# Attention phase: transposed query tiles taken out of PSUM by the vector engine instead of the scalar engine, with the scores' start condition adapted

A Trainium2 kernel in raw Bass, reviewed for correctness before it was run.

## The reference

~~~python
import numpy as np
import jax
import jax.numpy as jnp
def _softmax(x, axis=-1):
    return jax.nn.softmax(x, axis=axis)
def _gelu(x):
    return jax.nn.gelu(x, approximate=True)
def _silu(x):
    return jax.nn.silu(x)
def _sigmoid(x):
    return jax.nn.sigmoid(x)
def _layernorm(x, axis=-1, eps=1e-05):
    m = jnp.mean(x, axis=axis, keepdims=True)
    v = jnp.var(x, axis=axis, keepdims=True)
    return (x - m) / jnp.sqrt(v + eps)
def _scatter_add(tgt, idx, src, axis=0):
    return tgt.at[idx].add(src)
def _segment_sum(src, seg, n):
    return jax.ops.segment_sum(src, seg, n)
kernel_name = 'mk_metaformer_d1_conv_nchw384_r2_16ce35'
def setup_inputs(seed: int=0):
    np.random.seed(seed)
    _w = jnp.asarray
    def _rec_inputs():
        import jax
        import jax.numpy as jnp
        _gk = jax.random.key(seed)
        x = -0.0001538 + 1 * jax.random.normal(jax.random.fold_in(_gk, 1), (16, 192, 32, 32), jnp.float32)
        return x
    x = _rec_inputs()
    def _L0_conv_setup():
        import jax, jax.numpy as jnp
        import numpy as np
        NUM_HEADS = 8
        EPS = 1e-12
        def _l2norm(t):
            n = jnp.sqrt(jnp.sum(t * t, axis=-1, keepdims=True))
            return t / jnp.maximum(n, EPS)
        key = jax.random.key(seed)
        ks = jax.random.split(key, 4)
        B, C, H, W = (16, 192, 32, 32)
        x = jax.random.normal(ks[0], (B, C, H, W), dtype=jnp.float32)
        temperature = jnp.ones((NUM_HEADS, 1, 1), dtype=jnp.float32)
        qkv_w = jax.random.normal(ks[1], (3 * C, C), dtype=jnp.float32) * (1.0 / np.sqrt(C))
        qkv_b = jnp.zeros((3 * C,), dtype=jnp.float32)
        proj_w = jax.random.normal(ks[2], (C, C), dtype=jnp.float32) * (1.0 / np.sqrt(C))
        proj_b = jnp.zeros((C,), dtype=jnp.float32)
        return {'x': x, 'temperature': temperature, 'qkv_w': qkv_w, 'qkv_b': qkv_b, 'proj_w': proj_w, 'proj_b': proj_b}
    _L0_conv_all = _L0_conv_setup()
    _L0_conv_in = {k: v for k, v in _L0_conv_all.items() if k in ('temperature', 'qkv_w', 'qkv_b', 'proj_w', 'proj_b')}
    del _L0_conv_all
    def _L0_ffn_setup():
        import jax, jax.numpy as jnp
        import numpy as np
        NUM_EXPERTS = 4
        TOP_K = 2
        DIM = 192
        HID = 4 * DIM
        key = jax.random.key(seed)
        ks = jax.random.split(key, 5)
        B, S = (16, 1024)
        scale_in = 1.0 / np.sqrt(DIM)
        scale_hid = 1.0 / np.sqrt(HID)
        return {'x': jax.random.normal(ks[0], (B, S, DIM), dtype=jnp.float32), 'gate_w': jax.random.normal(ks[1], (DIM, NUM_EXPERTS), dtype=jnp.float32) * scale_in, 'gate_b': jnp.zeros((NUM_EXPERTS,), dtype=jnp.float32), 'w1': jax.random.normal(ks[2], (NUM_EXPERTS, DIM, HID), dtype=jnp.float32) * scale_in, 'b1': jnp.zeros((NUM_EXPERTS, HID), dtype=jnp.float32), 'w2': jax.random.normal(ks[3], (NUM_EXPERTS, HID, DIM), dtype=jnp.float32) * scale_hid, 'b2': jnp.zeros((NUM_EXPERTS, DIM), dtype=jnp.float32)}
    _L0_ffn_all = _L0_ffn_setup()
    _L0_ffn_in = {k: v for k, v in _L0_ffn_all.items() if k in ('gate_w', 'gate_b', 'w1', 'b1', 'w2', 'b2')}
    del _L0_ffn_all
    return {'x': x, 'L0_conv_temperature': _L0_conv_in['temperature'], 'L0_conv_qkv_w': _L0_conv_in['qkv_w'], 'L0_conv_qkv_b': _L0_conv_in['qkv_b'], 'L0_conv_proj_w': _L0_conv_in['proj_w'], 'L0_conv_proj_b': _L0_conv_in['proj_b'], 'L0_ffn_gate_w': _L0_ffn_in['gate_w'], 'L0_ffn_gate_b': _L0_ffn_in['gate_b'], 'L0_ffn_w1': _L0_ffn_in['w1'], 'L0_ffn_b1': _L0_ffn_in['b1'], 'L0_ffn_w2': _L0_ffn_in['w2'], 'L0_ffn_b2': _L0_ffn_in['b2']}
def reference(x, L0_conv_temperature, L0_conv_qkv_w, L0_conv_qkv_b, L0_conv_proj_w, L0_conv_proj_b, L0_ffn_gate_w, L0_ffn_gate_b, L0_ffn_w1, L0_ffn_b1, L0_ffn_w2, L0_ffn_b2):
    import jax
    import jax.numpy as jnp
    def _L0_conv_ref(x, temperature, qkv_w, qkv_b, proj_w, proj_b):
        import jax, jax.numpy as jnp
        import numpy as np
        NUM_HEADS = 8
        EPS = 1e-12
        def _l2norm(t):
            n = jnp.sqrt(jnp.sum(t * t, axis=-1, keepdims=True))
            return t / jnp.maximum(n, EPS)
        B, C, H, W = x.shape
        nH = NUM_HEADS
        hd = C // nH
        N = H * W
        x_flat = x.reshape(B, C, N).transpose(0, 2, 1)
        qkv = x_flat @ qkv_w.T + qkv_b
        qkv = qkv.reshape(B, N, 3, nH, hd).transpose(2, 0, 3, 1, 4)
        q, k, v = (qkv[0], qkv[1], qkv[2])
        q = _l2norm(q)
        k = _l2norm(k)
        attn = jnp.einsum('bhnd,bhmd->bhnm', q, k) * temperature
        attn = jax.nn.softmax(attn, axis=-1)
        out = jnp.einsum('bhnm,bhmd->bhnd', attn, v)
        out = out.transpose(0, 2, 1, 3).reshape(B, N, C)
        out = out @ proj_w.T + proj_b
        return out.transpose(0, 2, 1).reshape(B, C, H, W)
    def _L0_ffn_ref(x, gate_w, gate_b, w1, b1, w2, b2):
        import jax, jax.numpy as jnp
        import numpy as np
        NUM_EXPERTS = 4
        TOP_K = 2
        DIM = 192
        HID = 4 * DIM
        scores = jnp.einsum('bsd,de->bse', x, gate_w) + gate_b
        probs = jax.nn.softmax(scores, axis=-1)
        topk_vals, topk_idx = jax.lax.top_k(probs, TOP_K)
        mask = jnp.sum(jax.nn.one_hot(topk_idx, NUM_EXPERTS, dtype=probs.dtype), axis=-2)
        masked = probs * mask
        masked = masked / (jnp.sum(masked, axis=-1, keepdims=True) + 1e-09)
        h = jax.nn.gelu(jnp.einsum('bsd,edh->ebsh', x, w1) + b1[:, None, None, :], approximate=False)
        y = jnp.einsum('ebsh,ehd->ebsd', h, w2) + b2[:, None, None, :]
        out = jnp.einsum('bse,ebsd->bsd', masked, y)
        return out
    def _gn(v, G=32, eps=1e-05):
        B_, C_, H_, W_ = v.shape
        g = v.reshape(B_, G, C_ // G, H_, W_)
        m = jnp.mean(g, axis=(2, 3, 4), keepdims=True)
        s = jnp.var(g, axis=(2, 3, 4), keepdims=True)
        return ((g - m) / jnp.sqrt(s + eps)).reshape(v.shape)
    def _ln_c(v, eps=1e-06):
        m = jnp.mean(v, axis=1, keepdims=True)
        s = jnp.var(v, axis=1, keepdims=True)
        return (v - m) / jnp.sqrt(s + eps)
    def _ln_t(v, eps=1e-05):
        m = jnp.mean(v, axis=-1, keepdims=True)
        s = jnp.var(v, axis=-1, keepdims=True)
        return (v - m) / jnp.sqrt(s + eps)
    def _to_tokens(v):
        B_, C_, H_, W_ = v.shape
        return v.reshape(B_, C_, H_ * W_).transpose(0, 2, 1)
    def _from_tokens(t, like):
        B_, C_, H_, W_ = like.shape
        return t.transpose(0, 2, 1).reshape(B_, C_, H_, W_)
    x = x + _L0_conv_ref(_ln_c(x), L0_conv_temperature, L0_conv_qkv_w, L0_conv_qkv_b, L0_conv_proj_w, L0_conv_proj_b)
    t = _to_tokens(x)
    t = t + _L0_ffn_ref(_ln_t(t), L0_ffn_gate_w, L0_ffn_gate_b, L0_ffn_w1, L0_ffn_b1, L0_ffn_w2, L0_ffn_b2)
    x = _from_tokens(t, x)
    return x
_drawn_inputs = setup_inputs
def setup_inputs(seed=0):
    import zlib
    import numpy as np
    out = dict(_drawn_inputs(seed))
    spreads = {'L0_conv_temperature': (1.0, 0.2),
     'L0_conv_qkv_b': (0.0, 0.1),
     'L0_conv_proj_b': (0.0, 0.1),
     'L0_ffn_gate_b': (0.0, 0.1),
     'L0_ffn_b1': (0.0, 0.1),
     'L0_ffn_b2': (0.0, 0.1)}
    factors = {}
    for name, (base, spread) in spreads.items():
        noise = np.random.default_rng([zlib.crc32(name.encode()), seed]).standard_normal(out[name].shape)
        drawn = base * np.exp(spread * noise) if base else spread * noise
        out[name] = jnp.asarray(drawn.astype(out[name].dtype))
    for name, factor in factors.items():
        out[name] = (out[name] * factor).astype(out[name].dtype)
    return out
~~~

## The kernel before

This version passed the check below.

Parts that the change does not touch are left out, as marked.

~~~python
from contextlib import ExitStack
import concourse.bass as bass
from concourse import mybir
F32 = mybir.dt.float32
F16 = mybir.dt.float16
I32 = mybir.dt.int32
ALU = mybir.AluOpType
ACT = mybir.ActivationFunctionType
AX = mybir.AxisListType
B, C, NTOK = 16, 192, 1024
NH, HD = 8, 24
P = 128
HC = C // 2
NT = NTOK // P
HALF = 512
QKV = 3 * C
QCOLS = QKV // 2
NE, HID = 4, 4 * C
NK = HID // P
WSCALE = 64.0
EXP_RANGE = 60.0
KROWS = 4 * HD
GH = NH // 2
UNITS = NH * NT
PRING = 8
QRING = 2
LN1_EPS, LN2_EPS, NORM_EPS = 1e-6, 1e-5, 1e-12
MAGIC = 1597463007.0
PRODUCTS = [(0, 0, P), (1, 1, P), (2, 2, P), (0, 3, P), (1, 4, 64)]
class Steps:
    def __init__(self, eng, sem, base=0):
        self.eng, self.sem, self.base, self.n = eng, sem, base, 0
    def mark(self, ins):
        ins.then_inc(self.sem, 1)
        self.n += 1
        return self.n
    def wait(self, n):
        self.eng.wait_ge(self.sem, self.base + n)
    def now(self, ins):
        self.wait(self.mark(ins))
def rsqrt(eng, steps, v, y, t, part):
    if part == 0:
        rsqrt_guess(eng, steps, v, y, t)
    steps.now(eng.scalar_tensor_tensor(t, y, -0.5, y, ALU.mult, ALU.mult))
    steps.now(eng.tensor_tensor(t, t, v, ALU.mult))
    steps.now(eng.scalar_tensor_tensor(y, t, 1.5, y, ALU.add, ALU.mult))
def rsqrt_guess(eng, steps, v, y, t):
    steps.now(eng.tensor_scalar(t.bitcast(I32), v.bitcast(I32), 1, None, ALU.logical_shift_right))
    steps.now(eng.tensor_scalar(y.bitcast(I32), t.bitcast(I32), -1.0, MAGIC, ALU.mult, ALU.add))
def mean_and_var(eng, steps, stats, mean, var, t, eps, done=None):
    steps.mark(eng.tensor_tensor(mean, stats[:, :, 1], stats[:, :, 4], ALU.add))
    steps.mark(eng.tensor_tensor(t, stats[:, :, 1], stats[:, :, 4], ALU.subtract))
    steps.now(eng.tensor_tensor(var, stats[:, :, 2], stats[:, :, 5], ALU.add))
    steps.mark(eng.tensor_scalar(mean, mean, 0.5, 0.0, ALU.mult, ALU.add))
    steps.mark(eng.tensor_scalar(t, t, 0.5, 0.0, ALU.mult, ALU.add))
    steps.now(eng.tensor_scalar(var, var, 1.0 / C, eps, ALU.mult, ALU.add))
    steps.now(eng.tensor_tensor(t, t, t, ALU.mult))
    last = eng.tensor_tensor(var, var, t, ALU.add)
    if done is None:
        steps.now(last)
    else:
        last.then_inc(done, 1)
def post_order():
    out = []
    for r in range(NT + 2):
        out += [(k, r - lag) for lag, k in enumerate("abc") if 0 <= r - lag < NT]
    return out
ROUND0, ROUND = 13, 5
POST_SLOTS = [(1, 3, 4), (1, 3, 4)] + [(3, 4)] * (NT - 1)
def unit_jobs():
    post = iter(post_order())
    jobs = {u: [("x", u)] for u in range(NT)}
    jobs.update({u: [next(post)] for u in range(NT, ROUND0 - 1)})
    jobs[ROUND0 - 1] = [("n", 0)]
    for r in range(NT + 2):
        u = ROUND0 + ROUND * r
        jobs.update({u + v: [] for v in range(ROUND)})
        if r < NT:
            jobs[u].append(("u", r))
            jobs[u + 1].append(("v", r))
        if r >= 2:
            jobs[u].append(("q", r - 2))
            jobs[u + 2].append(("k", r - 2))
        if r + 1 < NT:
            jobs[u + 2].append(("n", r + 1))
        for v in POST_SLOTS[r] if r <= NT else ():
            jobs[u + v].append(next(post))
    assert next(post, None) is None and jobs[ROUND0 + ROUND * (NT + 1) + 2][-1] == ("k", NT - 1)
    return jobs
JOBS = unit_jobs()
ON_SCALAR = "qkn"
PRE_STEPS = 63
POST_STEPS = 8
def has_pre(img):
    return not isinstance(img, int) or img + 1 < B
def has_post(img):
    return not isinstance(img, int) or img >= 1
def jobs_at(img, u):
    return [(k, t) for k, t in JOBS.get(u, []) if (has_post(img) if k in "abc" else has_pre(img))]
def jobs_of(img):
    return [j for u in range(UNITS) for j in jobs_at(img, u)]
def count(jobs, scalar=None):
    return sum(scalar is None or (k in ON_SCALAR) == scalar for k, _ in jobs)
def jobs_before(img, scalar=None):
    if isinstance(img, int) and img <= 1 or isinstance(img, int) and img == B:
        return sum(count(jobs_of(i), scalar) for i in range(-1, img))
    return jobs_before(1, scalar) + count(jobs_of(2), scalar) * (img - 1)
def attention_phase(nc, ctx, x, temp, qkv_w, qkv_b, proj_w, proj_b, x1_tokens):
    def sb(name, shape, dt=F32):
        return ctx.enter_context(nc.sbuf_tensor(name, shape, dt))
    def sem(name):
        return ctx.enter_context(nc.semaphore(name))
    x_img = x.rearrange("b (k c) h w -> b c k (h w)", k=2)
    x1_img = x1_tokens.rearrange("(b t p) c -> b p t c", p=P, t=NT)
    ident = sb("ident", [P, P])
    ident16 = sb("ident16", [P, P], F16)
    w_qkv = sb("w_qkv", [P, 5, QKV], F16)
    w_proj = sb("w_proj", [HC, 2, C])
    bias_qkv = sb("bias_qkv", [P, QKV])
    bias_proj = sb("bias_proj", [P, C])
    temps = sb("temps", [P, NH])
    shift = sb("shift", [P, 2, NH])
    x_in = sb("x_in", [HC, 2, NTOK])
    x_tok = sb("x_tok", [P, NT, C])
    x_res = sb("x_res", [P, 2, NT, C])
    stats = sb("stats", [P, NT, 6])
    mean = sb("mean", [P, NT])
    var = sb("var", [P, NT])
    rstd = sb("rstd", [P, NT])
    tmp8 = sb("tmp8", [P, NT])
    xn = sb("xn", [P, C])
    xn_split = sb("xn_split", [P, 2, 2 * C], F16)
    xn_t = sb("xn_t", [P, 2, 3, P], F16)
    qk = sb("qk", [P, NT, 2 * NH, HD])
    qk_sq = sb("qk_sq", [P, 2 * NH, HD])
    sumsq = sb("sumsq", [P, NT, 2 * NH])
    inv_norm = sb("inv_norm", [P, NT, 2 * NH])
    minus_half = sb("minus_half", [P, 2 * NH])
    qk_split = sb("qk_split", [P, QRING, 2 * NH, 4, HD], F16)
    v_aug = sb("v_aug", [P, 2, NT, NH, 32])
    stacks = sb("stacks", [KROWS, 2, 2, NH, NTOK], F16)
    probs = sb("probs", [P, PRING, NTOK])
    o_sb = sb("o_sb", [P, 2, 2, NTOK])
    o_norm = sb("o_norm", [P, 2, C])
    o_rec = sb("o_rec", [P, NH])
    o_t = sb("o_t", [HC, 2, 2, P])
    x1 = sb("x1", [P, NT, C])
    flat = probs[:, :, :].rearrange("p r n -> p (r n)")
    w_src = flat[0:HC, 0:6 * 2 * C].rearrange("p (j c) -> p j c", j=6)
    p_src = flat[0:HC, 2304:2304 + 2 * C].rearrange("p (j c) -> p j c", j=2)
    w_f32 = flat[:, 3072:3072 + 3 * QKV].rearrange("p (s n) -> p s n", s=3)
    ps_s = ctx.enter_context(nc.psum_tensor("ps_s", [P, 2, 2, HALF], F32))
    ps_o = ctx.enter_context(nc.psum_tensor("ps_o", [P, 2, HALF], F32))
    ps_m = ctx.enter_context(nc.psum_tensor("ps_m", [P, 2, HALF], F32))
    s_const = sem("s_const")
    s_zero = sem("s_zero")
    s_x1_free = sem("s_x1_free")
    s_wload = sem("s_wload")
    s_bload = sem("s_bload")
    s_wt = sem("s_wt")
    s_wt_free = sem("s_wt_free")
    s_setup = sem("s_setup")
    with nc.Block() as block:
        @block.sync
        def _(sp):
            wv = qkv_w.rearrange("(j r) c -> r j c", r=HC)
            sp.dma_start(w_src[:, :, 0:C], wv).then_inc(s_wload, 16)
            sp.dma_start(w_src[:, :, C:2 * C], wv).then_inc(s_wload, 16)
            sp.dma_start(p_src, proj_w.rearrange("(j r) c -> r j c", r=HC)).then_inc(s_wload, 16)
            sp.dma_start(bias_qkv[:, :], qkv_b.rearrange("(a n) -> a n", a=1).to_broadcast([P, QKV])).then_inc(s_bload, 16)
            sp.dma_start(bias_proj[:, :], proj_b.rearrange("(a n) -> a n", a=1).to_broadcast([P, C])).then_inc(s_bload, 16)
            sp.dma_start(temps[:, :], temp.rearrange("h a b -> (a b) h").to_broadcast([P, NH])).then_inc(s_bload, 16)
        @block.gpsimd
        def _(pool):
            pool.memset(ident[:, :], 0.0).then_inc(s_zero, 1)
            pool.memset(ident16[:, :], 0.0).then_inc(s_zero, 1)
            pool.wait_ge(s_zero, 2)
            for m in (ident, ident16):
                pool.affine_select(out=m[:, :], in_=m[:, :], compare_op=ALU.not_equal, fill=1.0, base=0,
                                   pattern=[[-1, P]], channel_multiplier=1).then_inc(s_const, 1)
            own = Steps(pool, s_const, 2)
            own.now(pool.memset(v_aug[:, :, :, :, HD:HD + 1], 1.0))
            own.now(pool.memset(v_aug[:, :, :, :, HD + 1:32], 0.0))
            pool.memset(x1[:, 0, 0:1], 0.0).then_inc(s_x1_free, 16)
        @block.tensor
        def _(pe):
            pe.wait_ge(s_const, 1)
            pe.wait_ge(s_wload, 48)
            n = 0
            for s, lo in ((0, 0), (1, P), (2, 64)):
                for j in range(6):
                    if n >= 2:
                        pe.wait_ge(s_wt_free, n - 1)
                    pe.transpose(ps_m[:, n % 2, 0:HC], w_src[:, j, lo:lo + P], ident[0:HC, 0:HC]).then_inc(s_wt, 1)
                    n += 1
            for k in range(2):
                for j in range(2):
                    pe.wait_ge(s_wt_free, n - 1)
                    pe.transpose(ps_m[0:HC, n % 2, 0:HC], p_src[:, j, k * HC:(k + 1) * HC],
                                 ident[0:HC, 0:HC]).then_inc(s_wt, 1)
                    n += 1
        @block.vector
        def _(dve):
            st = Steps(dve, s_setup)
            n = 0
            for s in range(3):
                for j in range(6):
                    dve.wait_ge(s_wt, n + 1)
                    dve.tensor_scalar(w_f32[:, s, j * HC:(j + 1) * HC], ps_m[:, n % 2, 0:HC], WSCALE, None,
                                      ALU.mult).then_inc(s_wt_free, 1)
                    n += 1
            for k in range(2):
                for j in range(2):
                    dve.wait_ge(s_wt, n + 1)
                    dve.tensor_copy(w_proj[:, k, j * HC:(j + 1) * HC],
                                    ps_m[0:HC, n % 2, 0:HC]).then_inc(s_wt_free, 1)
                    n += 1
            dve.wait_ge(s_wt_free, n)
            st.now(dve.tensor_copy(w_qkv[:, 0:3, :], w_f32))
            st.now(dve.tensor_tensor(w_qkv[:, 3, :], w_f32[:, 0, :], w_qkv[:, 0, :], ALU.subtract))
            st.now(dve.tensor_tensor(w_qkv[0:64, 4, :], w_f32[0:64, 1, :], w_qkv[0:64, 1, :], ALU.subtract))
            dve.wait_ge(s_bload, 48)
            st.now(dve.memset(minus_half[:, :], -0.5))
            st.now(dve.tensor_scalar(shift[:, 0, :], temps[:, :], -1.0, None, ALU.mult))
            st.now(dve.tensor_tensor(shift[:, 1, :], shift[:, 0, :], temps[:, :], ALU.max))
            st.now(dve.tensor_scalar(shift[:, 0, :], shift[:, 1, :], -EXP_RANGE, 0.0, ALU.add, ALU.max))
            st.now(dve.tensor_scalar(shift[:, 1, :], shift[:, 0, :], -1.0, None, ALU.mult))
    s_x = sem("s_x")
    s_job = sem("s_job")
    s_job_done = sem("s_job_done")
    s_job_act = sem("s_job_act")
    s_xn = sem("s_xn")
    s_qk = sem("s_qk")
    s_scores = sem("s_scores")
    s_probs = sem("s_probs")
    s_pv = sem("s_pv")
    s_o = sem("s_o")
    s_pre = sem("s_pre")
    s_var = sem("s_var")
    s_rstd = sem("s_rstd")
    s_res = sem("s_res")
    s_sumsq = sem("s_sumsq")
    s_inv = sem("s_inv")
    s_post = sem("s_post")
    def wait_taken(eng, img, job):
        n = job if isinstance(job, int) else jobs_of(img).index(job)
        if n < 0:
            img, n = img - 1, n + len(jobs_of(img - 1))
        scalar = jobs_of(img)[n][0] in ON_SCALAR
        eng.wait_ge(s_job_act if scalar else s_job_done,
                    jobs_before(img, scalar) + count(jobs_of(img)[:n + 1], scalar))
    def sp_image(sp, img):
        if not isinstance(img, int) or img + 2 < B:
            sp.wait_ge(s_job, jobs_before(img) + jobs_of(img).index(("x", NT - 1)) + 1)
            nxt = img + 2 if isinstance(img, int) else (img + 2) % B
            sp.dma_start(x_in[:, :, :], x_img[nxt]).then_inc(s_x, 16)
        if has_post(img):
            wait_taken(sp, img, ("c", NT - 1))
            sp.dma_start(x1_img[img - 1], x1[:, :, :]).then_inc(s_x1_free, 16)
    def scores(pe, img, par, u):
        g, m, j = u // (UNITS // 2), u % (UNITS // 2) // GH, u % GH
        h = g * GH + j
        if u == 0:
            wait_taken(pe, img, -1)
        if not (isinstance(img, int) and UNITS * img + u < 2):
            pe.wait_ge(s_probs, UNITS * img + (u - 1))
        for f in range(2):
            mm = pe.matmul(ps_s[:, u % 2, f, :], stacks[:, par, 1, h, m * P:(m + 1) * P],
                           stacks[:, par, 0, h, f * HALF:(f + 1) * HALF], start=True, stop=True)
        mm.then_inc(s_scores, 1)
    def pv(pe, img, par, k):
        p, f = k // 2, k % 2
        g, m = p // (UNITS // 4), p % (UNITS // 4) // 2
        if f == 0:
            pe.wait_ge(s_probs, UNITS * img + 2 * p + 2)
        if p % (UNITS // 4) == 0 and not (isinstance(img, int) and img == 0 and g == 0):
            pe.wait_ge(s_o, 4 * img + 2 * g + f - 1)
        for u in (2 * p, 2 * p + 1):
            j = u % GH
            mm = pe.matmul(ps_o[32 * j:32 * j + 32, f, :], v_aug[:, par, m, g * GH + j, :],
                           probs[:, u % PRING, f * HALF:(f + 1) * HALF], start=(m == 0), stop=(m == NT - 1))
        mm.then_inc(s_pv, 1)
    def products(pe, out, slot, cols):
        for i, (c, w, rows) in enumerate(PRODUCTS):
            mm = pe.matmul(out, xn_t[0:rows, slot, c, :], w_qkv[0:rows, w, cols], start=(i == 0), stop=(i == 4))
        return mm
    def pe_job(pe, img, par, n, job):
        kind, t = job
        bank = ps_m[:, n % 2, :]
        if not (isinstance(img, int) and img == -1 and n < 2):
            wait_taken(pe, img, n - 2)
        tile = slice(t * P, (t + 1) * P)
        npre = NT * (img + 1)
        if kind == "x":
            if t == 0:
                pe.wait_ge(s_x, 16 * (img + 2))
            for k in range(2):
                mm = pe.transpose(bank[:, k * HC:(k + 1) * HC], x_in[:, k, tile], ident[0:HC, 0:HC])
        elif kind == "n":
            pe.wait_ge(s_xn, npre + t + 1)
            b16 = bank.bitcast(F16)
            for k in range(3):
                mm = pe.transpose(b16[:, k * P:(k + 1) * P], xn_split[:, t % 2, k * P:(k + 1) * P], ident16[:, :])
        elif kind in "uv":
            if kind == "u":
                wait_taken(pe, img, ("n", t))
            off = QCOLS * "uv".index(kind)
            mm = products(pe, bank[:, 0:QCOLS], t % 2, slice(off, off + QCOLS))
        elif kind in "qk":
            if kind == "q":
                pe.wait_ge(s_qk, npre + t + 1)
            b16 = bank.bitcast(F16)
            for h in range(NH):
                mm = pe.transpose(b16[0:4 * HD, h * P:(h + 1) * P],
                                  qk_split[:, t % QRING, NH * "qk".index(kind) + h, :, :].rearrange("p a d -> p (a d)"),
                                  ident16[:, :])
        elif kind == "a":
            if t == 0:
                pe.wait_ge(s_o, 4 * img)
            for g in range(2):
                mm = pe.transpose(bank[:, g * P:(g + 1) * P], o_sb[:, 1 - par, g, tile], ident[:, :])
        elif kind == "b":
            wait_taken(pe, img, ("a", t))
            for k in range(2):
                mm = pe.transpose(bank[0:HC, k * P:(k + 1) * P], o_norm[:, t % 2, k * HC:(k + 1) * HC], ident[:, :])
        else:
            wait_taken(pe, img, ("b", t))
            for k in range(2):
                mm = pe.matmul(bank[:, 0:C], o_t[:, t % 2, k, :], w_proj[:, k, :], start=(k == 0), stop=(k == 1))
        mm.then_inc(s_job, 1)
    def pe_image(pe, img, par, attend=True):
        n = 0
        for u in range(UNITS):
            if attend:
                scores(pe, img, par, u)
            if u >= 3 and attend:
                pv(pe, img, par, u - 3)
            elif u < 3 and has_post(img):
                pv(pe, img - 1, 1 - par, UNITS - 3 + u)
            for job in jobs_at(img, u):
                pe_job(pe, img, par, n, job)
                n += 1
    def act_image(act, img, par, attend=True):
        n = 0
        for u in range(UNITS):
            if attend:
                act.wait_ge(s_scores, UNITS * img + u + 1)
                if not (isinstance(img, int) and UNITS * img + u < PRING):
                    act.wait_ge(s_pv, UNITS * img + 2 * ((u - PRING) // 2) + 2)
                h = u // (UNITS // 2) * GH + u % GH
                act.activation(probs[:, u % PRING, :], ps_s[:, u % 2, :, :].rearrange("p f n -> p (f n)"),
                               ACT.Exp, bias=shift[:, 1, h:h + 1], scale=temps[:, h:h + 1]).then_inc(s_probs, 1)
            for kind, t in jobs_at(img, u):
                if kind in ON_SCALAR:
                    act.wait_ge(s_job, jobs_before(img) + n + 1)
                if kind == "n":
                    act.activation(xn_t[:, t % 2, :, :].rearrange("p k n -> p (k n)"),
                                   ps_m[:, n % 2, :].bitcast(F16)[:, 0:3 * P], ACT.Copy).then_inc(s_job_act, 1)
                elif kind in "qk":
                    act.activation(stacks[:, 1 - par, "qk".index(kind), :, t * P:(t + 1) * P],
                                   ps_m[:, n % 2, :].bitcast(F16)[0:KROWS, :].rearrange("p (h n) -> p h n", h=NH),
                                   ACT.Copy).then_inc(s_job_act, 1)
                n += 1
    def take_o(dve, img, par, g, f):
        dve.wait_ge(s_pv, UNITS * img + UNITS // 2 * (g + 1) - 1 + f)
        dve.tensor_copy(o_sb[:, par, g, f * HALF:(f + 1) * HALF], ps_o[:, f, :]).then_inc(s_o, 1)
    def dve_job(dve, img, par, n, job, pre, post):
        kind, t = job
        done = jobs_before(img, False) + count(jobs_of(img)[:n], False)
        bank = ps_m[:, n % 2, :]
        dve.wait_ge(s_job, jobs_before(img) + n + 1)
        if not (isinstance(img, int) and img == -1 and n == 0):
            dve.wait_ge(s_job_done, done)
        nxt = 1 - par
        if kind == "x":
            if t == 0 and not (isinstance(img, int) and img == -1):
                dve.wait_ge(s_res, img + 1)
            dve.bn_stats(stats[:, t, :], bank[:, 0:C])
            dve.tensor_copy(x_tok[:, t, :], bank[:, 0:C]).then_inc(s_job_done, 1)
        elif kind == "u":
            dve.scalar_tensor_tensor(qk[:, t, :, :].rearrange("p h d -> p (h d)")[:, 0:QCOLS], bank[:, 0:QCOLS],
                                     1.0 / WSCALE, bias_qkv[:, 0:QCOLS], ALU.mult, ALU.add).then_inc(s_job_done, 1)
        elif kind == "v":
            dve.scalar_tensor_tensor(v_aug[:, nxt, t, :, 0:HD], bank[:, HC:HC + C].rearrange("p (h d) -> p h d", d=HD),
                                     1.0 / WSCALE, bias_qkv[:, 2 * C:QKV].rearrange("p (h d) -> p h d", d=HD),
                                     ALU.mult, ALU.add)
            dve.scalar_tensor_tensor(qk[:, t, :, :].rearrange("p h d -> p (h d)")[:, QCOLS:2 * C], bank[:, 0:HC],
                                     1.0 / WSCALE, bias_qkv[:, QCOLS:2 * C], ALU.mult, ALU.add).then_inc(s_job_done, 1)
        elif kind == "a":
            o = bank[:, 0:2 * P].rearrange("p (h d) -> p h d", d=32)
            post.now(dve.reciprocal(o_rec[:, :], o[:, :, HD]))
            dve.tensor_tensor(o_norm[:, t % 2, :].rearrange("p (h d) -> p h d", d=HD), o[:, :, 0:HD],
                              o_rec[:, :].unsqueeze(2).to_broadcast([P, NH, HD]), ALU.mult).then_inc(s_job_done, 1)
        elif kind == "b":
            dve.tensor_copy(o_t[:, t % 2, :, :].rearrange("p k n -> p (k n)"),
                            bank[0:HC, 0:2 * P]).then_inc(s_job_done, 1)
        else:
            if t == 0:
                dve.wait_ge(s_x1_free, 16 * img)
                if not has_pre(img):
                    dve.wait_ge(s_res, img)
            dve.tensor_tensor(x1[:, t, :], bank[:, 0:C], x_res[:, nxt, t, :], ALU.add).then_inc(s_job_done, 1)
    def split_rows(dve, img, t, pre):
        if t == 0:
            dve.wait_ge(s_rstd, img + 2)
        else:
            dve.wait_ge(s_xn, NT * (img + 1) + t)
        if t >= 2:
            wait_taken(dve, img, ("n", t - 2))
        pre.now(dve.tensor_scalar(xn[:, :], x_tok[:, t, :], mean[:, t:t + 1], rstd[:, t:t + 1],
                                  ALU.subtract, ALU.mult))
        pre.now(dve.tensor_copy(xn_split[:, t % 2, 0:C], xn[:, :]))
        dve.tensor_tensor(xn_split[:, t % 2, C:2 * C], xn[:, :], xn_split[:, t % 2, 0:C],
                          ALU.subtract).then_inc(s_xn, 1)
    def head_norms(dve, img, t, pre):
        wait_taken(dve, img, ("v", t))
        if not (isinstance(img, int) and img == -1 and t == 0):
            dve.wait_ge(s_sumsq, NT * (img + 1) + t)
        pre.now(dve.tensor_tensor(qk_sq[:, :, :], qk[:, t, :, :], qk[:, t, :, :], ALU.mult))
        dve.tensor_reduce(sumsq[:, t, :], qk_sq[:, :, :], AX.X, ALU.add).then_inc(s_sumsq, 1)
    def split_heads(dve, img, t, pre, part):
        q2, k2 = (qk[:, t, NH * i:NH * (i + 1), :].unsqueeze(2).to_broadcast([P, NH, 2, HD]) for i in range(2))
        qs, ks = (qk_split[:, t % QRING, NH * i:NH * (i + 1), :, :] for i in range(2))
        if part == 0:
            dve.wait_ge(s_inv, NT * (img + 1) + t + 1)
            pre.now(dve.scalar_tensor_tensor(qk[:, t, :, :],
                                             inv_norm[:, t, :].unsqueeze(2).to_broadcast([P, 2 * NH, HD]),
                                             1.0 / NORM_EPS, qk[:, t, :, :], ALU.min, ALU.mult))
        elif part == 1:
            if t >= QRING:
                wait_taken(dve, img, ("k", t - QRING))
            pre.mark(dve.tensor_copy(qs[:, :, 0:4:2, :], q2))
            pre.now(dve.tensor_copy(ks[:, :, 0:2, :], k2))
            pre.mark(dve.tensor_tensor(qs[:, :, 1:4:2, :], q2, qs[:, :, 0:4:2, :], ALU.subtract))
        else:
            dve.tensor_tensor(ks[:, :, 2:4, :], k2, ks[:, :, 0:2, :], ALU.subtract).then_inc(s_qk, 1)
    def pool_image(pool, img, par):
        pool.wait_ge(s_var, img + 2)
        pool.tensor_tensor(rstd[:, :], var[:, :], minus_half[:, 0:NT], ALU.pow).then_inc(s_rstd, 1)
        for t in range(NT):
            pool.wait_ge(s_sumsq, NT * (img + 1) + t + 1)
            pool.tensor_tensor(inv_norm[:, t, :], sumsq[:, t, :], minus_half[:, :], ALU.pow).then_inc(s_inv, 1)
        if has_post(img):
            wait_taken(pool, img, ("c", NT - 1))
        else:
            wait_taken(pool, img, ("x", NT - 1))
        pool.tensor_tensor(x_res[:, 1 - par, :, :], x_tok[:, :, :],
                           bias_proj[:, :].unsqueeze(1).to_broadcast([P, NT, C]), ALU.add).then_inc(s_res, 1)
    def dve_image(dve, img, par, attend=True):
        n = 0
        pre = Steps(dve, s_pre, PRE_STEPS * (img + 1))
        post = Steps(dve, s_post, POST_STEPS * (img - 1))
        if has_pre(img) and not (isinstance(img, int) and img == -1):
            dve.wait_ge(s_xn, NT * (img + 1))
            dve.wait_ge(s_qk, NT * (img + 1))
        for u in range(UNITS):
            if u in (1, 2) and has_post(img):
                take_o(dve, img - 1, 1 - par, 1, u - 1)
            if u in (33, 34) and attend:
                take_o(dve, img, par, 0, u - 33)
            for job in jobs_at(img, u):
                if job[0] not in ON_SCALAR:
                    dve_job(dve, img, par, n, job, pre, post)
                n += 1
            if has_pre(img):
                if u == NT:
                    wait_taken(dve, img, ("x", NT - 1))
                    mean_and_var(dve, pre, stats, mean[:, :], var[:, :], tmp8[:, :], LN1_EPS, s_var)
                if u == ROUND0 - 2:
                    for t in range(2):
                        split_rows(dve, img, t, pre)
                r, v = divmod(u - ROUND0, ROUND)
                if v == 1 and 0 <= r < NT:
                    head_norms(dve, img, r, pre)
                if v == 2 and 0 <= r and r + 2 < NT:
                    split_rows(dve, img, r + 2, pre)
                if v in (0, 3, 4) and 0 < r <= NT:
                    split_heads(dve, img, r - 1, pre, (0, 3, 4).index(v))
        if has_post(img):
            assert post.n == POST_STEPS, post.n
# ... lines 481 to 527 left out
BT = 4
BTOK = BT * P
NBLK = B * NTOK // BTOK
STEPS = NE * NK
LAG = 2
HBUF, HSPLIT = 3, 4
MLP_PRE_STEPS = 59
SPLIT_STEPS = 3
F_AT, N_AT, G_AT = 4, 11, 15
EXP_AT, GATE_AT = 16, 17
# ... lines 538 to 554 left out
def mlp_phase(nc, ctx, x1_tokens, gate_w, gate_b, w1, b1, w2, b2, out):
    def sb(name, shape, dt=F32):
        return ctx.enter_context(nc.sbuf_tensor(name, shape, dt))
    def sem(name):
        return ctx.enter_context(nc.semaphore(name))
    x1_blk = x1_tokens.rearrange("(q t p) c -> q p t c", p=P, t=BT)
    out_img = out.rearrange("b (k c) h w -> b c k (h w)", k=2)
    ident = sb("m_ident", [P, P])
    ident16 = sb("m_ident16", [P, P], F16)
    w1_sb = sb("w1_sb", [P, NE, 5, HID], F16)
    w2_sb = sb("w2_sb", [P, NE, 2, NK, C], F16)
    wg_sb = sb("wg_sb", [P, 5, NE], F16)
    bias1 = sb("bias1", [P, NE * NK])
    bias2 = sb("bias2", [P, NE, C])
# ... lines 569 to 580 left out
    xn = sb("m_xn", [P, BT, C])
    xn_split = sb("m_xn_split", [P, BT, 2 * C], F16)
    xn_t = sb("m_xn_t", [P, 2, 3, BTOK], F16)
    h_f32 = sb("h_f32", [P, HBUF, BTOK])
    h_split = sb("h_split", [P, HSPLIT, 2, BTOK], F16)
    acc = sb("acc", [P, 2, BT, C])
    logits = sb("logits", [P, BT, NE])
# ... lines 588 to 597 left out
    ps_h = ctx.enter_context(nc.psum_tensor("ps_h", [P, HBUF, BTOK], F32))
    ps_y = ctx.enter_context(nc.psum_tensor("ps_y", [P, 2, 2, 512], F32))
    ps_j = ctx.enter_context(nc.psum_tensor("ps_j", [P, 512], F32))
# ... lines 601 to 669 left out
    s_job = sem("m_job")
    s_job_done = sem("m_job_done")
    s_xn = sem("m_xn")
    s_w1 = sem("m_h")
# ... lines 674 to 684 left out
    def sp_block(sp, blk, img, half):
        if not isinstance(blk, int) or blk >= 1:
            sp.wait_ge(s_job_done, mlp_job_base(blk) + BT)
            sp.dma_start(out_img[img][:, :, half * BTOK:(half + 1) * BTOK], y_out[:, :, :]).then_inc(s_out, 16)
        if not isinstance(blk, int) or blk + 2 < NBLK:
            nxt = blk + 2 if isinstance(blk, int) else (blk + 2) % NBLK
            sp.wait_ge(s_acc0, blk + 2)
            sp.dma_start(x1_in[:, :, :], x1_blk[nxt]).then_inc(s_x1, 16)
    def first_product(pe, blk, par, n):
        e, k = n // NK, n % NK
        if n == 0:
            pe.wait_ge(s_job_done, mlp_job_base(blk))
        if not (isinstance(blk, int) and STEPS * blk + n < HBUF):
            pe.wait_ge(s_gelu, STEPS * blk + n - HBUF + 1)
# ... lines 699 to 715 left out
    def pe_mlp_job(pe, blk, par, base, j, job):
        kind, t = job
        if not (first(blk) and j == 0):
            pe.wait_ge(s_job_done, base + j)
        if kind == "f":
            if t == 0:
                pe.wait_ge(s_acc, NE * blk)
            for k in range(2):
                mm = pe.transpose(ps_j[0:HC, k * P:(k + 1) * P], acc[:, 1 - par, t, k * HC:(k + 1) * HC], ident[:, :])
        elif kind == "n":
            if t == 0:
                pe.wait_ge(s_xn, blk + 2)
            b16 = ps_j[:, :].bitcast(F16)
            for k in range(3):
                mm = pe.transpose(b16[:, k * P:(k + 1) * P], xn_split[:, t, k * P:(k + 1) * P], ident16[:, :])
# ... lines 731 to 736 left out
    def pe_block(pe, blk, par, main=True):
        base, j = mlp_job_base(blk), 0
        for n in range(STEPS):
            if main:
                first_product(pe, blk, par, n)
            if n >= LAG and main:
                second_product(pe, blk, n - LAG)
            elif n < LAG and (not isinstance(blk, int) or blk >= 1):
                second_product(pe, blk - 1, STEPS - LAG + n)
            for job in mlp_jobs_at(blk, n):
# ... lines 747 to 779 left out
    def mlp_dve_job(dve, blk, par, base, j, job, pre):
        kind, t = job
        dve.wait_ge(s_job, base + j + 1)
        if not (first(blk) and j == 0):
            dve.wait_ge(s_job_done, base + j)
        if kind == "f":
            if t == 0:
                dve.wait_ge(s_out, 16 * blk)
            dve.tensor_copy(y_out[:, :, t * P:(t + 1) * P],
                            ps_j[0:HC, 0:2 * P].rearrange("p (k n) -> p k n", k=2)).then_inc(s_job_done, 1)
        elif kind == "n":
            dve.tensor_copy(xn_t[:, 1 - par, :, t * P:(t + 1) * P],
                            ps_j[:, :].bitcast(F16)[:, 0:3 * P].rearrange("p (k n) -> p k n", k=3)).then_inc(s_job_done, 1)
        else:
            dve.scalar_tensor_tensor(logits[:, :, :], ps_j[:, 0:BT * NE].rearrange("p (t e) -> p t e", e=NE),
                                     1.0 / WSCALE, bias_g[:, :].unsqueeze(1).to_broadcast([P, BT, NE]),
                                     ALU.mult, ALU.add).then_inc(s_job_done, 1)
            dve.wait_ge(s_job_done, base + j + 1)
            pre.now(dve.tensor_reduce(top[:, :], logits[:, :, :], AX.X, ALU.max))
            dve.tensor_tensor(logits[:, :, :], logits[:, :, :], top[:, :].unsqueeze(2).to_broadcast([P, BT, NE]),
                              ALU.subtract).then_inc(s_logit, 1)
    def gate_weights(dve, blk, nxt, pre):
        dve.wait_ge(s_exp, blk + 2)
        dve.wait_ge(s_logit, blk + 2)
# ... lines 804 to 819 left out
        pre.now(dve.reciprocal(total[:, :], total[:, :]))
        pre.now(dve.tensor_tensor(gates[:, nxt, :, :], prob[:, :, :], bc(total[:, :]), ALU.mult))
        pre.now(dve.tensor_scalar(gates_w[:, nxt, :, :], gates[:, nxt, :, :], 1.0 / WSCALE, None, ALU.mult))
    def start_acc(dve, blk, nxt, t, pre):
        src = x1_in[:, t, :]
        for e in range(NE):
            ins = dve.scalar_tensor_tensor(acc[:, nxt, t, :], bias2[:, e, :], gates[:, nxt, t, e:e + 1], src,
                                           ALU.mult, ALU.add)
            src = acc[:, nxt, t, :]
            if t < BT - 1 or e < NE - 1:
                pre.now(ins)
# ... lines 831 to 833 left out
    def dve_block(dve, blk, par, main=True):
        base, j = mlp_job_base(blk), 0
        has_pre = not isinstance(blk, int) or blk + 1 < NBLK
        has_post = not isinstance(blk, int) or blk >= 1
        nxt = 1 - par
        pre = Steps(dve, s_pre, MLP_PRE_STEPS * (blk + 1))
        own = Steps(dve, s_own, NE * (BT - 1) * blk)
        if has_post:
            own.base = own.base - (BT - 1)
        for n in range(STEPS):
            if n == 2 and has_post:
                add_expert(dve, blk - 1, nxt, NE - 1, own)
            if main and n in (8, 14, 20):
                add_expert(dve, blk, par, (n - 8) // NK, own)
# ... lines 848 to 872 left out
            if has_pre:
                if n == GATE_AT:
                    gate_weights(dve, blk, nxt, pre)
                if n in (18, 19, 21, 22):
                    start_acc(dve, blk, nxt, (18, 19, 21, 22).index(n), pre)
        if has_pre:
            assert pre.n == MLP_PRE_STEPS, pre.n
# ... lines 880 to 924 left out
_INS = ['x', 'L0_conv_temperature', 'L0_conv_qkv_w', 'L0_conv_qkv_b', 'L0_conv_proj_w', 'L0_conv_proj_b',
        'L0_ffn_gate_w', 'L0_ffn_gate_b', 'L0_ffn_w1', 'L0_ffn_b1', 'L0_ffn_w2', 'L0_ffn_b2']
_OUTS = [((B, C, 32, 32), 'float32')]
def metaformer_block(nc, x, temp, qkv_w, qkv_b, proj_w, proj_b, gate_w, gate_b, w1, b1, w2, b2, out, x1_tokens=None):
    if x1_tokens is None:
        x1_tokens = nc.dram_tensor("x1_tokens", [B * NTOK, C], F32, kind="Internal").ap()
# ... lines 931 to 934 left out
def kernel(**inputs):
# ... lines 936 to 940 left out
    for name in _INS:
        a = _np.ascontiguousarray(inputs[name])
        arrays[f"in_{name}_dram"] = a
        args.append(nc.dram_tensor(f"in_{name}_dram", a.shape, mybir.dt.from_np(a.dtype), kind="ExternalInput").ap())
    for i, (shape, dtype) in enumerate(_OUTS):
        dt = mybir.dt.from_np(_np.dtype(dtype))
        args.append(nc.dram_tensor(f"out_{i}_dram", shape, dt, kind="ExternalOutput").ap())
# ... lines 948 to 951 left out
~~~

## The change

The scalar engine carries the softmax exponentials and also copied the transposed query, key and normalised-input tiles out of PSUM. This version gives the query copies to the vector engine, so that the scalar engine has eight fewer copies per image between exponentials. The job table still derives every wait value from `ON_SCALAR`. The scores of an image now wait for the last query copy on the vector engine's semaphore and for the last key copy on the scalar engine's.

~~~diff
--- before.py
+++ after.py
@@ -87,9 +87,9 @@
             jobs[u + v].append(next(post))
     assert next(post, None) is None and jobs[ROUND0 + ROUND * (NT + 1) + 2][-1] == ("k", NT - 1)
     return jobs
 JOBS = unit_jobs()
-ON_SCALAR = "qkn"
+ON_SCALAR = "kn"
 PRE_STEPS = 63
 POST_STEPS = 8
 def has_pre(img):
     return not isinstance(img, int) or img + 1 < B
@@ -260,9 +260,11 @@
     def scores(pe, img, par, u):
         g, m, j = u // (UNITS // 2), u % (UNITS // 2) // GH, u % GH
         h = g * GH + j
         if u == 0:
-            wait_taken(pe, img, -1)
+            last = jobs_of(img - 1)
+            for kind in "qk":
+                wait_taken(pe, img, last.index((kind, NT - 1)) - len(last))
         if not (isinstance(img, int) and UNITS * img + u < 2):
             pe.wait_ge(s_probs, UNITS * img + (u - 1))
         for f in range(2):
             mm = pe.matmul(ps_s[:, u % 2, f, :], stacks[:, par, 1, h, m * P:(m + 1) * P],
@@ -355,9 +357,9 @@
                     act.wait_ge(s_job, jobs_before(img) + n + 1)
                 if kind == "n":
                     act.activation(xn_t[:, t % 2, :, :].rearrange("p k n -> p (k n)"),
                                    ps_m[:, n % 2, :].bitcast(F16)[:, 0:3 * P], ACT.Copy).then_inc(s_job_act, 1)
-                elif kind in "qk":
+                elif kind in ON_SCALAR:
                     act.activation(stacks[:, 1 - par, "qk".index(kind), :, t * P:(t + 1) * P],
                                    ps_m[:, n % 2, :].bitcast(F16)[0:KROWS, :].rearrange("p (h n) -> p h n", h=NH),
                                    ACT.Copy).then_inc(s_job_act, 1)
                 n += 1
@@ -385,8 +387,11 @@
                                      1.0 / WSCALE, bias_qkv[:, 2 * C:QKV].rearrange("p (h d) -> p h d", d=HD),
                                      ALU.mult, ALU.add)
             dve.scalar_tensor_tensor(qk[:, t, :, :].rearrange("p h d -> p (h d)")[:, QCOLS:2 * C], bank[:, 0:HC],
                                      1.0 / WSCALE, bias_qkv[:, QCOLS:2 * C], ALU.mult, ALU.add).then_inc(s_job_done, 1)
+        elif kind == "q":
+            dve.tensor_copy(stacks[:, nxt, 0, :, t * P:(t + 1) * P],
+                            bank.bitcast(F16)[0:KROWS, :].rearrange("p (h n) -> p h n", h=NH)).then_inc(s_job_done, 1)
         elif kind == "a":
             o = bank[:, 0:2 * P].rearrange("p (h d) -> p h d", d=32)
             post.now(dve.reciprocal(o_rec[:, :], o[:, :, HD]))
             dve.tensor_tensor(o_norm[:, t % 2, :].rearrange("p (h d) -> p h d", d=HD), o[:, :, 0:HD],
~~~

## The check

The check is the build for the chip, then a run in the instruction-level simulator with its race detector on. The run must end, and the outputs must be finite and agree with the reference within bounds. The ways it can end:

A. it passes
B. a data race: two accesses to the same memory (SBUF, PSUM or DRAM) that nothing orders, a PSUM bank conflict among them
C. a semaphore race: a wait that different increments can meet, or an increment or clear that is not ordered with a wait and can change what the wait sees
D. deadlock or hang: instructions wait on each other for ever, whether the build finds the cycle, the simulator stops, or the run times out
E. NaN or inf turns up in an output or on the way
F. wrong values: finite, but they differ from the reference by more than the check allows
G. a read of memory that was never written or still holds another tile's data, or an access out of bounds
H. the build refuses the kernel: no space, an operand or instruction that the hardware rules do not allow, or a check of the builder such as low-precision accumulation
I. the chip stops the program with an error

## The review, before the run

**Start of scores (RAW on `stacks`).** This place deserves the least trust. The old `wait_taken(pe, img, -1)` covered both copies because one engine made them in order.
- The job list of a producing image ends with `("q", 7)` at unit 58 and `("k", 7)` at unit 60. Round 9 has no post slot.
- The new loop passes `last.index(...) - len(last)`, which is -2 and -1. `wait_taken` maps these to `img - 1` and picks `s_job_done` for q and `s_job_act` for k.
- A full image has 72 jobs, now 56 vector and 16 scalar. Both waits therefore ask for the whole image's total on their semaphore. DVE has no later job in that image, and each engine increments in order, so all eight q and k tiles are covered.
- If a symbolic loop includes img 1, image 0 is counted as if it had post jobs. The value is `jobs_before(1, False) - 56 + 56`, and likewise `-16 + 16` for scalar. Both are exact.

**Counts elsewhere.** `jobs_before`, `count` and `wait_taken` all read `ON_SCALAR`, so sync, pool, PE and DVE waits move together. `s_job_done` is incremented only by DVE and `s_job_act` only by ACT. Each DVE job first waits for its own earlier ones (`dve.wait_ge(s_job_done, done)`). `head_norms` waits through `("v", r)`, which now counts `("q", r-2)`. DVE took that one unit earlier, so it does not wait on itself. The q copy uses neither `pre` nor `post`, so `PRE_STEPS` and `POST_STEPS` stay valid.

**WAR on `stacks[:, nxt, 0]`.** Scores of `img - 1` read this half.
- ACT used to be ordered by its own `s_scores` waits; DVE has none.
- DVE does pass `take_o(dve, img - 1, ..., 1, ...)` at units 1 and 2, which waits for the last pv of `img - 1`.
- That pv waited on `s_probs`, and each exponential waited on `s_scores`. The first q copy comes at unit 23, so the order holds transitively. The `s_job` wait gives it again through PE program order.

**PSUM banks.** Image job counts are 48, 72 or 24, all even, so the `n % 2` parity carries across images. PE job n waits for job n-2 on whichever engine took it. The next image's x0 waits for q7 on `s_job_done`, and x1 for k7 on `s_job_act`. DVE and ACT can read `ps_m` together only in different banks.

**`qk_split` reuse.** `split_heads` part 1 waits for `("k", t - QRING)`. The k transposes follow the q transposes on PE, so both reads are finished.

**Deadlock.**
- PE's q_t needs `s_qk`, raised by DVE in round t+1 at offset 4, one unit before DVE waits for q_t.
- In that unit PE needs exponentials up to u-2, the n tile taken at u-3, and post jobs taken at u-2 and u-1. All of these precede the DVE wait.
- At unit 33 `take_o` waits for pv 30, which PE issues before that unit's jobs.
- Units 53 and 58 gain a new DVE wait. q7 follows the split at unit 57, and the next image's scores need that finished copy. No cycle appears.

**Branches.** `elif kind == "q"` precedes the final `else`, so q does not fall into the residual addition. On ACT, `elif kind in ON_SCALAR` leaves only k after n, with index 1.

**Shapes and dtypes.** Source and destination are both [96, 8, 128] fp16, with the same views ACT used. The Trainium skill's PSUM page lets VectorE read any dtype from PSUM; the narrow-write restriction does not apply because the output is in SBUF. The MLP phase already does such a copy from `ps_j`. Values are fp16 to fp16, so numerics do not change.

**Residual doubt.** The loop driver is not shown. It could hard-code a count, or an extra register-based wait could matter to the builder.

A 93%, B 2%, C 1%, D 1.5%, E 0.2%, F 0.8%, G 0.3%, H 1%, I 0.2%

Forecast: A.

## The result

The version passed the check.

## An earlier try

An earlier version of this change read memory that it had not written, or went out of bounds:

~~~text
RuntimeError: Attempt to read data for psum tensor ps_m (id: 3) accessed memory that's partially uninitialized
~~~

From that version to this one:

~~~diff
--- before.py
+++ after.py
@@ -255,19 +255,21 @@
             nxt = img + 2 if isinstance(img, int) else (img + 2) % B
             sp.dma_start(x_in[:, :, :], x_img[nxt]).then_inc(s_x, 16)
         if has_post(img):
             wait_taken(sp, img, ("c", NT - 1))
             sp.dma_start(x1_img[img - 1], x1[:, :, :]).then_inc(s_x1_free, 16)
     def scores(pe, img, par, u):
         g, m, j = u // (UNITS // 2), u % (UNITS // 2) // GH, u % GH
         h = g * GH + j
         if u == 0:
-            wait_taken(pe, img, -1)
+            last = jobs_of(img - 1)
+            for kind in "qk":
+                wait_taken(pe, img, last.index((kind, NT - 1)) - len(last))
         if not (isinstance(img, int) and UNITS * img + u < 2):
             pe.wait_ge(s_probs, UNITS * img + (u - 1))
         for f in range(2):
             mm = pe.matmul(ps_s[:, u % 2, f, :], stacks[:, par, 1, h, m * P:(m + 1) * P],
                            stacks[:, par, 0, h, f * HALF:(f + 1) * HALF], start=True, stop=True)
         mm.then_inc(s_scores, 1)
     def pv(pe, img, par, k):
         p, f = k // 2, k % 2
         g, m = p // (UNITS // 4), p % (UNITS // 4) // 2
@@ -350,19 +352,19 @@
                 h = u // (UNITS // 2) * GH + u % GH
                 act.activation(probs[:, u % PRING, :], ps_s[:, u % 2, :, :].rearrange("p f n -> p (f n)"),
                                ACT.Exp, bias=shift[:, 1, h:h + 1], scale=temps[:, h:h + 1]).then_inc(s_probs, 1)
             for kind, t in jobs_at(img, u):
                 if kind in ON_SCALAR:
                     act.wait_ge(s_job, jobs_before(img) + n + 1)
                 if kind == "n":
                     act.activation(xn_t[:, t % 2, :, :].rearrange("p k n -> p (k n)"),
                                    ps_m[:, n % 2, :].bitcast(F16)[:, 0:3 * P], ACT.Copy).then_inc(s_job_act, 1)
-                elif kind in "qk":
+                elif kind in ON_SCALAR:
                     act.activation(stacks[:, 1 - par, "qk".index(kind), :, t * P:(t + 1) * P],
                                    ps_m[:, n % 2, :].bitcast(F16)[0:KROWS, :].rearrange("p (h n) -> p h n", h=NH),
                                    ACT.Copy).then_inc(s_job_act, 1)
                 n += 1
     def take_o(dve, img, par, g, f):
         dve.wait_ge(s_pv, UNITS * img + UNITS // 2 * (g + 1) - 1 + f)
         dve.tensor_copy(o_sb[:, par, g, f * HALF:(f + 1) * HALF], ps_o[:, f, :]).then_inc(s_o, 1)
     def dve_job(dve, img, par, n, job, pre, post):
         kind, t = job
~~~

## Which parts matter

Each of these was run through the same check:

- the change without its part at lines 91 to 91 (from `ON_SCALAR = "qkn"`) of the kernel before: passed the check
- the change without its part at lines 264 to 264 (from `wait_taken(pe, img, -1)`) of the kernel before: failed with a data race ("RaceCondition: Single-core race (core 0) / READ(stacks) without proper synchronization with prior op WRITE(stacks) which is DVE instruction #166, but this READ is only synchronized with DVE instructions through #165. / Prior Instruction I-5643 : DVE TensorCopy wait:S[s_job_done]>=31 out=[dt.float16@stacks_set+896:[[32768, 96], [1024, 8], [1, 128]]] in=[dt.float16@ps_m_set:[[2048, 96], [1, 1024]]]  update:S[s_job_done]++1")
- the change without its part at lines 389 to 389 (from `elif kind == "a":`) of the kernel before: was refused by the build ("ValueError: I-5468: sem-ge-imm wait on semaphore #102 (s_x1_free) compares with -16, which the hardware reads as unsigned 4294967280. A wait value must be between 0 and 2147483647. /   line 951, in kernel: r = _run(nc, [arrays], core_ids=[0])")

## Why

The change moves one producer of `stacks` from ACT to DVE. The diff has four parts. Three were run with the part left out, and an earlier try covers the fourth.

**Start of the scores.** Job `("q", 7)` comes at unit 58 and `("k", 7)` at unit 60. While ACT made both copies, one wait for the last job covered both. Now q raises `s_job_done` and k raises `s_job_act`, so the loop with `wait_taken(pe, img, last.index((kind, NT - 1)) - len(last))` waits on each.

Image -1 has 48 jobs, of which 32 are vector jobs (x, u, v, q) and 16 are scalar jobs (n, k). Image 0 therefore waits for `s_job_done` at 32 and `s_job_act` at 16.

With `wait_taken(pe, img, -1)` kept, the run failed with a race on `stacks`. The unordered write is `stacks_set+896` with `wait:S[s_job_done]>=31`. Since 896 is 7 × 128, that is tile 7 of the q half, and its increment makes 32: the q7 copy of image -1.

The PE was ordered behind earlier DVE work only. Its q7 transposes waited for `s_qk` and for job n-2, which is q6. No wait told the PE that q7 itself had been copied.

**The ACT branch.** `elif kind in ON_SCALAR` replaced `elif kind in "qk"`. The earlier try still had the literal, and it stopped on a read of `ps_m` that was "partially uninitialized". It differs from this version in this line and in the scores wait. Leaving out the scores edit alone gives a race instead, so this line is what removed that failure.

The mechanism follows from the code. With q outside `ON_SCALAR`, ACT skipped `act.wait_ge(s_job, ...)` but still copied.
- q0 is job 16 of image -1, in bank 0, and the copy reads all 512 fp32 columns.
- Setup and the earlier jobs write at most `QCOLS` = 288 columns there, in jobs u and v.
- Only the q and k transposes fill the bank, so an unwaited read at q0 finds columns never written.

The message names no instruction, so the match with q0 is inferred. That old branch would also have raised `s_job_act` eight times too often in each image that has q jobs. That fault by itself was not run.

**The DVE branch.** Without `elif kind == "q"`, a q job falls into the final `else`, where t == 0 leads to `dve.wait_ge(s_x1_free, 16 * img)`. For image -1 that is -16, and the build refused exactly that value on `s_x1_free`.

**The table.** With `ON_SCALAR = "qkn"` kept, the rest still passed. `dve_image` never hands q to `dve_job`, ACT copies it as before, and both score waits fall on `s_job_act`, at 23 and 24 for image 0. The other three edits thus pass the check under either setting, and this string alone moves the work.

**Held by code alone.** The next image's q copies overwrite the half that the previous image's scores read. `take_o` at units 1 and 2 waits for the last `pv` of that image, and the first q copy comes at unit 23. PE job n waits for job n-2 on whichever engine took it, and the per-image job counts 48, 72 and 24 are even, so the bank parity carries over. No run removed either order.

**Not settled.** The loop driver is left out above. No run shows whether the move makes the kernel faster, and a version with only the q wait at the scores was not run.

## On a chip

The Trainium skill's PSUM page says that a VectorE read and a ScalarE read of one bank and quadrant at once raise an error and mostly return wrong data. The move makes DVE read `ps_m` for q while ACT may be reading it for k, and the code keeps the two in different banks by `n % 2` and the wait for job n-2. No run on a chip is shown.

## The review in hindsight

The review was right, and the step that decided it was the count at the start of the scores. It named this place as deserving the least trust, resolved the two waits to q7 on `s_job_done` and k7 on `s_job_act`, and found that they ask for the full totals. The run with the old single wait raced on exactly that copy.

Its check that "`elif kind == "q"` precedes the final `else`, so q does not fall into the residual addition" was borne out too. Without the branch the build refused a wait that, in the code printed, only that `else` contains.

The ACT guard got one sentence, "leaves only k after n, with index 1". That is correct, but the literal "qk" in that line is one of the two places where the earlier try differed, and the one its failure goes with. Adding that the guard must agree with the `s_job` wait just above it, which also tests `ON_SCALAR`, would have shown why the line matters. The verdict did not depend on it.

## What to carry to other kernels

When one of two copies moves to another engine, look for every wait on "the last job" that covered both only because one engine did them in order; each engine's semaphore then needs its own wait, unless the reader is already ordered behind that engine's copy. Search the dispatch code for literals that repeat the old assignment: a branch that still takes the job, or a catch-all `else` that now receives it, runs with another job's waits or with none. Here keeping the single wait gave a race, the stale literal goes with an uninitialised PSUM read, and the missing branch was refused by the build.
